# A change to a kernel

A Trainium2 kernel in raw Bass. Each change is traced through the code before it is run; then its result is given, and at the end why.

## The inputs

From the reference program:

~~~python
kernel_name = 'mk_xattn_ffn_d2_seqx_r8_6b52ad'
~~~

The reference program's inputs, by name, type and shape:

~~~text
x: float32 [8, 128, 512]
ctx_4096: float32 [8, 128, 512]
L0_xattn_Wt: float32 [128, 128]
L0_xattn_Wp: float32 [128, 128]
L0_xattn_Wg: float32 [128, 128]
L0_xattn_Wz: float32 [128, 16]
L0_xattn_gn_w: float32 [128]
L0_xattn_gn_b: float32 [128]
L0_ffn_weight_q: float32 [512, 512]
L0_ffn_fp8_scales: float32 [2048]
L0_ffn_bias: float32 [512]
L1_xattn_Wq: float32 [1536, 512]
L1_xattn_Wk: float32 [384, 512]
L1_xattn_Wv: float32 [384, 512]
L1_xattn_Wo: float32 [512, 1536]
L1_ffn_kernel: float32 [512, 512]
L1_ffn_bias: float32 [512]
~~~

## The kernel

This version passes the check below. Parts that the changes do not touch are left out, as marked.

~~~python
from contextlib import ExitStack
import concourse.bass as bass
from concourse import mybir
F32 = mybir.dt.float32
F32R = mybir.dt.float32r
BF16 = mybir.dt.bfloat16
ALU = mybir.AluOpType
ACT = mybir.ActivationFunctionType
AX = mybir.AxisListType
P = 128
B = 8
D = 512
KC = D // P
GROUPS = 8
GROUP = P // GROUPS
H, KV, HD = 16, 4, 96
G = H // KV
HQ, HKV = H * HD, KV * HD
S = 2 * P
EPS = 1e-5
SCALE = HD ** -0.5
BOUND8, BOUND16 = 127.0, 32767.0
MAGIC = 1.5 * 2.0 ** 23
PASS = 4
PASSES = B // PASS
Q_COL = 0
KV_COL = Q_COL + KC * HQ
O_COL = KV_COL + KC * 2 * HKV
W_COLS = O_COL + HQ // P * D
UNIT = 1024
UNITS = W_COLS // UNIT
KERNEL_AFTER = 9
GN_BANK = 7
KMAX_BANK, KSCALE_BANK = 2, 3
HI, LO = 0, 1
def upto(b, per, k):
    return b * per + k
def wait_apart(eng, sem, count, passed):
    eng.wait_ge(sem, count)
    eng.sem_inc(passed, 1)
class Steps:
    def __init__(self, eng, sem, b, per):
        self.eng, self.sem, self.b, self.per, self.k = eng, sem, b, per, 0
    def done(self, ins):
        self.k += 1
        ins.then_inc(self.sem, 1)
    def settle(self):
        self.eng.wait_ge(self.sem, self.k if self.per is None else upto(self.b, self.per, self.k))
    def settle_apart(self, passed):
        wait_apart(self.eng, self.sem, upto(self.b, self.per, self.k), passed)
    def end(self):
        assert self.k == self.per, (self.k, self.per)
def products(nc, out, pairs):
    last = None
    n = len(pairs)
    for i, ((lh, ll), (rh, rl)) in enumerate(pairs):
        nc.tensor.matmul(out, lh, rh, start=(i == 0), stop=False)
        nc.tensor.matmul(out, lh, rl, start=False, stop=False)
        last = nc.tensor.matmul(out, ll, rh, start=False, stop=(i == n - 1))
    return last
def build(nc, x, ctx, ctx_t, consts, l0_w, wz_t, gn, ffn_w, ffn_scales, ffn_bias, weights,
          kernel_w, kernel_bias, out):
    with ExitStack() as stack:
        def sb(name, shape, dt, where=stack):
            return where.enter_context(nc.sbuf_tensor(name, shape, dt))
        def sem(name, where=stack):
            return where.enter_context(nc.semaphore(name))
        x2_dram = nc.dram_tensor("x2_scratch", [B * P, D], F32, kind="Internal").ap()
# ... lines 69 to 77 left out
        psum = stack.enter_context(nc.psum_tensor("psum", [P, 8, D], F32))
# ... lines 79 to 82 left out
def phase1(nc, sb_in, sem_in, psum, x, ctx, consts, l0_w, wz_t, gn, ffn_w, ffn_scales, ffn_bias,
           weights, kernel_w, kernel_bias, x2_dram, w_raw, w_split, ident, ident16, kernel_q, kernel_scale,
           bias_q):
    with ExitStack() as stack:
        def sb(name, shape, dt=F32):
            return sb_in(name, shape, dt, stack)
        def sem(name):
            return sem_in(name, stack)
# ... lines 91 to 136 left out
        def group(i):
            return range(i * PASS, (i + 1) * PASS)
        def unit_on_dve(u):
            return int(u % 3 == 2)
        def unit_low(eng, e, u):
            eng.wait_ge(unit_hi, u + 1)
            low, raw, high = (w[:, u * UNIT:(u + 1) * UNIT] for w in (w_split[LO], w_raw, w_split[HI]))
            e.tensor_tensor(low, raw, high.bitcast(F32), ALU.subtract)\
                .then_inc(unit_lo[unit_on_dve(u)], 1)
        with nc.Block() as block:
            @block.sync
            def _(sp):
                def rows_in(dst, src, i, arrived):
                    for b in group(i):
                        sp.dma_start(dst[:, b, :], src[b * P:(b + 1) * P, :]).then_inc(arrived[b], 16)
# ... lines 152 to 191 left out
                def ln_root(i, sem_in_, sem_out):
                    pool.wait_ge(sem_in_, i + 1)
                    inverse_root(rstd, mv[:, i * PASS:(i + 1) * PASS, 1], i, sem_out)
                def gn_root(i):
                    pool.wait_ge(gvar_ready, i + 1)
                    inverse_root(gn_t, gvar[:, i * PASS:(i + 1) * PASS], i, gn_rstd)
                def sums(i):
                    for b in group(i):
                        pool.wait_ge(ln0_done, b + 1)
                        pool.wait_ge(c_in[b], 16)
                        nc.gpsimd.tensor_tensor(xs[:, b, :], xs[:, b, :], cs[:, b, :], ALU.add)\
                            .then_inc(sum_done, 1)
                def biases(i):
                    for b in group(i):
                        pool.wait_ge(ln1_done, b + 1)
                        nc.gpsimd.tensor_tensor(xs[:, b, :], xs[:, b, :], ffn_bias_sb[:], ALU.add)\
                            .then_inc(bias_done, 1)
                def units(first, last):
                    for u in range(first, last):
                        if not unit_on_dve(u):
                            unit_low(pool, nc.gpsimd, u)
# ... lines 213 to 228 left out
            @block.scalar
            def _(act):
                def units(first, last):
                    for u in range(first, last):
                        act.wait_ge(unit_in[u], 16)
                        cols = slice(u * UNIT, (u + 1) * UNIT)
                        nc.scalar.copy(w_split[HI][:, cols], w_raw[:, cols]).then_inc(unit_hi, 1)
                def p_copy(i):
                    for b in group(i):
                        act.wait_ge(p_mm, b + 1)
                        nc.scalar.copy(t[:, b, :], psum[:, b % PASS, :]).then_inc(p_out, 1)
                def z_copy(i):
                    for b in group(i):
                        act.wait_ge(z_mm, b + 1)
                        act.wait_ge(weighed, b + 1)
                        nc.scalar.copy(t[:, b, :], psum[:, b % PASS, :]).then_inc(z_out, 1)
                def y_normal(i):
                    act.wait_ge(gn_done, 2 * i + 2)
                    for b in group(i):
                        nc.scalar.activation(t[:, b, :], t[:, b, :], ACT.Identity, bias=gn_t[:, b:b + 1],
                                             scale=gn_s[:, b:b + 1]).then_inc(y_out, 1)
                def ln_t_copy(first, last):
                    for b in range(first, last):
                        act.wait_ge(ln_t_mm, b + 1)
                        if b >= 2:
                            act.wait_ge(ffn_mm, b - 1)
                        nc.scalar.copy(ln_t[:, b % 2], psum[:, b % 2, :].rearrange("p (k t) -> p k t", k=KC))\
                            .then_inc(ln_t_out, 1)
                act.wait_ge(wzt_mm, 1)
                nc.scalar.copy(wzt_sb[:], psum[:, 7, 0:P]).then_inc(wzt_out, 1)
                p_copy(0)
                z_copy(0)
                p_copy(1)
                y_normal(0)
                z_copy(1)
                act.wait_ge(const_in, 32)
                nc.scalar.copy(ident16[:], ident[:]).then_inc(ident16_made, 1)
                units(0, 2)
                y_normal(1)
# ... lines 268 to 281 left out
            def _(v):
                s = Steps(v, step, 0, None)
                def columns(i):
                    return slice(i * PASS, (i + 1) * PASS)
# ... lines 286 to 299 left out
                def normalise(i, sem_in_, sem_out):
                    v.wait_ge(sem_in_, i + 1)
                    for b in group(i):
                        nc.vector.tensor_scalar(t[:, b, :], xs[:, b, :], mv[:, b, 0:1], rstd[:, b:b + 1],
                                                ALU.subtract, ALU.mult).then_inc(sem_out, 1)
# ... lines 305 to 313 left out
                def z_moments(i):
                    moments(i, t, lambda b: v.wait_ge(z_out, b + 1))
                    aggregate(i, None)
                    nc.vector.tensor_copy(gn_in[:, i, 1, :], mv[:, columns(i), 0]).then_inc(gn_ready, 1)
# ... lines 318 to 330 left out
                def group_variance(i):
                    at = columns(i)
                    v.wait_ge(dev_mm, i + 1)
                    nc.vector.scalar_tensor_tensor(gvar[:, at], psum[:, GN_BANK, 2 * PASS:3 * PASS], 1.0 / GROUP,
                                                   gn_s[:, at], ALU.mult, ALU.mult).then_inc(gvar_ready, 1)
# ... lines 336 to 361 left out
                def units(first, last):
                    for u in range(first, last):
                        if unit_on_dve(u):
                            unit_low(v, nc.vector, u)
# ... lines 366 to 374 left out
                def kernel_maxima():
                    v.wait_ge(kernel_in, 16)
                    nc.vector.tensor_reduce(k_max, k_raw.rearrange("p k n -> p n k"), AX.X, ALU.max,
                                            apply_absolute_value=True).then_inc(kmax_ready, 1)
# ... lines 379 to 409 left out
                for i in range(PASSES):
                    moments(i, xs, lambda b: v.wait_ge(x_in[b], 16))
                    aggregate(i, ln0_mv)
                    normalise(i, ln0_rstd, ln0_done)
# ... lines 414 to 443 left out
                def context_weights():
                    pe.wait_ge(l0_in, 16)
                    pe.wait_ge(wz_in, 16 * GROUPS)
                    nc.tensor.matmul(psum[:, 7, 0:P], l0_sb[:, 2, :], wz_blocks[:], start=True, stop=True)\
                        .then_inc(wzt_mm, 1)
# ... lines 449 to 464 left out
                def z(i):
                    for b in group(i):
                        pe.wait_ge(p_out, b + 1)
                        nc.tensor.matmul(psum[:, b % PASS, :], wzt_sb[:], cs[:, b, :], start=True, stop=True)\
                            .then_inc(z_mm, 1)
# ... lines 470 to 477 left out
                def deviation_sums(i):
                    pe.wait_ge(dev_ready, i + 1)
                    nc.tensor.matmul(psum[:, GN_BANK, 2 * PASS:3 * PASS], group_ones[:],
                                     dev[:, i * PASS:(i + 1) * PASS], start=True, stop=True).then_inc(dev_mm, 1)
                def transpose(b):
                    pe.wait_ge(ln1_done, b + 1)
                    if b >= 2:
                        pe.wait_ge(ln_t_out, b - 1)
                    for k in range(KC):
                        ins = nc.tensor.transpose(psum[:, b % 2, k * P:(k + 1) * P],
                                                  t[:, b, k * P:(k + 1) * P], ident[:])
                    ins.then_inc(ln_t_mm, 1)
# ... lines 490 to 503 left out
                def kernel_spread():
                    pe.wait_ge(diag_ready, 1)
                    for n in range(2):
                        nc.tensor.matmul(psum[:, (KSCALE_BANK, KMAX_BANK)[n], :], k_ones, k_diag[:, n, :],
                                         start=True, stop=True).then_inc(spread, 1)
# ... lines 509 to 540 left out
def phase2(nc, sb_in, sem_in, psum, ctx_t, x2_dram, out, w_split, ident, ident16, kernel_q,
           kernel_scale, bias_q):
    with ExitStack() as stack:
        def sb(name, shape, dt=F32):
            return sb_in(name, shape, dt, stack)
        def sem(name):
            return sem_in(name, stack)
        def weight(col, k, cols, start, width):
            at = col + k * cols + start
            return [w_split[p][:, at:at + width] for p in (HI, LO)]
        hid = sb("hid", [P, 2, KC, S], F32R)
        ctx_raw = sb("ctx_raw", [P, KC, P])
# ... lines 553 to 556 left out
        xq_t = sb("xq_t", [P, KC, P], BF16)
        q_t = sb("q_t", [HD, 2, H, P], F32R)
        k_t = sb("k_t", [HD, 2, KV, S], F32R)
        val = sb("val", [P, 2, 2, HKV], F32R)
        probs = sb("probs", [P, 2, G * S])
        q_sb = probs[:].rearrange("p a n -> p (a n)")[:, 0:HQ]
        p_t = sb("p_t", [P, 2, 2, G * P], F32R)
        o_t = sb("o_t", [P, 2, KV * 3, P], F32R)
        o_move = sb("o_move", [HD, 2, P], F32R)
        neg_max = sb("neg_max", [P, 2, G])
        rsum = sb("rsum", [P, 2, G])
        rinv = sb("rinv", [P, 2, G])
        stats = sb("stats2", [P, 2, 6])
        mv = sb("mv2", [P, 2, 2])
        rstd = sb("rstd2", [P, 2])
        small = sb("small2", [P, 8])
        minus_half, var_eps = sb("minus_half2", [P, 1]), sb("var_eps2", [P, 2])
        pool_passed, dve_passed, sp_passed = sem("pool_passed2"), sem("dve_passed2"), sem("sp_passed")
        pool_ready, lat_eps, c_eps = sem("pool_ready"), sem("lat_eps"), sem("c_eps")
        ctx_in, x2n_in, x2c_in, moved, stored = (
            sem("ctx_in"), sem("x2n_in"), sem("x2c_in"), sem("moved"), sem("stored"))
        lat_step, lat_rstd, c_rstd, c_step = sem("lat_step"), sem("lat_rstd"), sem("c_rstd"), sem("c_step")
        ctx_hi, ctx_lo, lat_mm, lat_hi, lat_lo = (
            sem("ctx_hi"), sem("ctx_lo"), sem("lat_mm"), sem("lat_hi"), sem("lat_lo"))
        v_mm, v_hi, v_lo = sem("v_mm"), sem("v_hi"), sem("v_lo")
        q_mm, q_out, qt_mm, qt_hi, qt_lo = sem("q_mm"), sem("q_out"), sem("qt_mm"), sem("qt_hi"), sem("qt_lo")
        kt_mm, kt_hi, kt_lo = sem("kt_mm"), sem("kt_hi"), sem("kt_lo")
        s_mm, max_done, exp_done, inv_done, scaled = (
            sem("s_mm"), sem("max_done"), sem("exp_done"), sem("inv_done"), sem("scaled"))
        pt_mm, pt_hi, pt_lo = sem("pt_mm"), sem("pt_hi"), sem("pt_lo")
        pv_mm, o_hi, o_lo = sem("pv_mm"), sem("o_hi"), sem("o_lo")
        wo_mm, x3_done, xq_done, xqt_mm, xqt_out, y_mm, y_biased, out_step, out_done = (
            sem("wo_mm"), sem("x3_done"), sem("xq_done"), sem("xqt_mm"), sem("xqt_out"), sem("y_mm"),
            sem("y_biased"), sem("out_step"), sem("out_done"))
        S_BANK = [2, 0]
        PT_BANK = [4, 5]
        PV_BANK, WO_BANK = 6, 7
        LAT_BANK = 7
        Q_BANK = [4, 5, 6]
        QT_BANK = [0, 1, 4, 5]
        KT_BANK = [7, 4]
        V_BANK = 6
        def scores(g):
            return psum[:, S_BANK[g % 2]:S_BANK[g % 2] + 2, :].rearrange("p a (h s) -> p (a h) s", s=S)
        DOUBLE = 16 * 3 * KV
        C_STEPS, SCALED_STEP = 14, 10
        with nc.Block() as block:
            @block.sync
            def _(sp):
                def load_next(n, row):
                    sp.dma_start(x2_next[:], x2_dram[bass.ds(row, P), :]).then_inc(x2n_in, 16)
                    sp.dma_start(ctx_raw[:], ctx_t[bass.ds(n, 1), :, :].rearrange("b (k p) t -> p (b k) t", p=P))\
                        .then_inc(ctx_in, 16)
                def move(b, g):
                    sp.wait_ge(o_lo, upto(b, KV, g + 1))
                    for c in range(3):
                        sp.dma_start(o_t[HD:P, :, 3 * g + c, :].bitcast(F32),
                                     o_move[32 * c:32 * c + 32, :, :].bitcast(F32)).then_inc(moved, 16)
                def store(b, row):
                    sp.wait_ge(out_done, b + 1)
                    sp.dma_start(out[bass.ds(row, P), :], x2_cur[:]).then_inc(stored, 16)
                    wait_apart(sp, stored, upto(b, 16, 16), sp_passed)
                def batch(b, last, f):
                    def row(n):
                        return n * P if isinstance(n, int) else sp.snap(n * P)
                    this = row(b)
                    before = None if last is None else row(last)
                    following = None if f is None else row(f)
                    move(b, 0)
                    move(b, 1)
                    if f is not None:
                        sp.wait_ge(lat_mm, b + 2)
                        sp.wait_ge(ctx_lo, b + 2)
                        load_next(f, following)
                    if last is not None:
                        store(last, before)
                    sp.dma_start(x2_cur[:], x2_dram[bass.ds(this, P), :]).then_inc(x2c_in, 16)
                    move(b, 2)
                    move(b, 3)
# ... lines 636 to 655 left out
                def latent_root(n):
                    wait_apart(pool, lat_step, upto(n, 3, 2), pool_passed)
                    inverse_root(n, 0, lat_eps, lat_rstd)
                def ctx_low(n):
                    pool.wait_ge(ctx_hi, n + 1)
                    nc.gpsimd.tensor_tensor(hid[:, LO, :, 0:P], ctx_raw[:], hid[:, HI, :, 0:P].bitcast(F32),
                                            ALU.subtract).then_inc(ctx_lo, 1)
                def dense_root(b):
                    wait_apart(pool, c_step, upto(b, C_STEPS, 2), pool_passed)
                    inverse_root(b, 1, c_eps, c_rstd)
                def dense_biased(b):
                    pool.wait_ge(c_step, upto(b, C_STEPS, SCALED_STEP))
                    nc.gpsimd.tensor_tensor(work[:], work[:], bias_q[:], ALU.add).then_inc(y_biased, 1)
# ... lines 669 to 680 left out
                def project(b, f):
                    if f is not None:
                        latent_root(f)
                    if b is not None:
                        dense_root(b)
                        dense_biased(b)
                    if f is not None:
                        ctx_low(f)
                    if b is not None:
                        quantise_out(b)
# ... lines 691 to 698 left out
            def _(act):
                def ctx_high(n):
                    if not isinstance(n, int) or n >= 1:
                        act.wait_ge(v_mm, upto(n, 2, 0))
                    act.wait_ge(ctx_in, upto(n, 16, 16))
                    nc.scalar.copy(hid[:, HI, :, 0:P], ctx_raw[:]).then_inc(ctx_hi, 1)
                def lat_high(n):
                    act.wait_ge(lat_mm, n + 1)
                    nc.scalar.copy(hid[:, HI, :, P:S], psum[:, LAT_BANK, :].rearrange("p (k t) -> p k t", k=KC))\
                        .then_inc(lat_hi, 1)
                def v_high(n, c):
                    act.wait_ge(v_mm, upto(n, 2, c + 1))
                    nc.scalar.copy(val[:, HI, c, :], psum[:, V_BANK, 0:HKV]).then_inc(v_hi, 1)
                def exps(b, g):
                    act.wait_ge(max_done, upto(b, KV, g + 1))
                    if g >= 2:
                        act.wait_ge(pt_mm, upto(b, 2 * KV, 2 * g - 2))
                    for h in range(G):
                        ins = nc.scalar.activation(
                            probs[:, g % 2, h * S:(h + 1) * S], scores(g)[:, h, :], ACT.Exp,
                            bias=neg_max[:, g % 2, h:h + 1], accum_out=rsum[:, g % 2, h:h + 1])
                    ins.then_inc(exp_done, 1)
                def pt_high(b, g):
                    for c in range(2):
                        act.wait_ge(pt_mm, upto(b, 2 * KV, 2 * g + c + 1))
                        if g >= 1:
                            act.wait_ge(pv_mm, upto(b, KV, g))
                        nc.scalar.copy(p_t[:, HI, c, :], psum[:, PT_BANK[c], :]).then_inc(pt_hi, 1)
                def o_high(b, g):
                    act.wait_ge(pv_mm, upto(b, KV, g + 1))
                    if g >= 1:
                        act.wait_ge(moved, upto(b, DOUBLE, 48 * g))
                    nc.scalar.copy(o_t[0:HD, HI, 3 * g:3 * g + 3, :],
                                   psum[0:HD, PV_BANK, 0:3 * P].rearrange("p (h t) -> p h t", h=3))
                    nc.scalar.copy(o_move[:, HI, :], psum[0:HD, PV_BANK, 3 * P:4 * P]).then_inc(o_hi, 1)
                def heads(b, n):
                    pt_high(b, 0)
                    exps(b, 2)
                    exps(b, 3)
                    o_high(b, 0)
                    pt_high(b, 1)
                    if n is not None:
                        kt_high(n, 0)
                    o_high(b, 1)
                    pt_high(b, 2)
                    o_high(b, 2)
                    pt_high(b, 3)
                    o_high(b, 3)
                def q_copy(n, j):
                    act.wait_ge(q_mm, upto(n, 3, j + 1))
                    nc.scalar.mul(q_sb[:, j * D:(j + 1) * D], psum[:, Q_BANK[j], :], SCALE).then_inc(q_out, 1)
                def kt_high(n, j):
                    act.wait_ge(kt_mm, upto(n, 2, j + 1))
                    nc.scalar.copy(k_t[:, HI, 2 * j:2 * j + 2, :],
                                   psum[0:HD, KT_BANK[j], :].rearrange("p (h s) -> p h s", h=2)).then_inc(kt_hi, 1)
                def qt_high(n, g):
                    act.wait_ge(qt_mm, upto(n, KV, g + 1))
                    nc.scalar.copy(q_t[:, HI, G * g:G * g + G, :],
                                   psum[0:HD, QT_BANK[g], :].rearrange("p (h t) -> p h t", h=G)).then_inc(qt_hi, 1)
                def quantised(b):
                    act.wait_ge(xqt_mm, b + 1)
                    nc.scalar.copy(xq_t[:], psum[:, WO_BANK, :].bitcast(BF16)[:, 0:D].rearrange(
                        "p (k t) -> p k t", k=KC)).then_inc(xqt_out, 1)
                def project(n, b, f):
                    q_copy(n, 0)
                    q_copy(n, 1)
                    qt_high(n, 0)
                    q_copy(n, 2)
                    qt_high(n, 1)
                    qt_high(n, 2)
                    qt_high(n, 3)
                    v_high(n, 0)
                    if b is not None:
                        quantised(b)
                    exps(n, 0)
                    exps(n, 1)
                    kt_high(n, 1)
                    v_high(n, 1)
                    if f is not None:
                        ctx_high(f)
                        lat_high(f)
                ctx_high(0)
                lat_high(0)
                kt_high(0, 0)
                project(0, None, 1)
                with act.Fori(0, B - 2) as b:
                    heads(b, b + 1)
                    project(b + 1, b, b + 2)
                heads(B - 2, B - 1)
                project(B - 1, B - 2, None)
                heads(B - 1, None)
                quantised(B - 1)
            @block.vector
            def _(v):
                def lat_moments(n):
                    v.wait_ge(x2n_in, upto(n, 16, 16))
                    nc.vector.bn_stats(stats[:, 0, :], x2_next[:]).then_inc(lat_step, 1)
                    wait_apart(v, lat_step, upto(n, 3, 1), dve_passed)
                    nc.vector.bn_aggr(mv[:, 0, :], stats[:, 0, :]).then_inc(lat_step, 1)
                def lat_normal(n):
                    v.wait_ge(lat_rstd, n + 1)
                    nc.vector.tensor_scalar(x2_next[:], x2_next[:], mv[:, 0, 0:1], rstd[:, 0:1], ALU.subtract,
                                            ALU.mult).then_inc(lat_step, 1)
                def low(dst, src, high, sem_out):
                    nc.vector.tensor_tensor(dst, src, high.bitcast(F32), ALU.subtract).then_inc(sem_out, 1)
                def lat_low(n):
                    v.wait_ge(lat_hi, n + 1)
                    low(hid[:, LO, :, P:S], psum[:, LAT_BANK, :].rearrange("p (k t) -> p k t", k=KC),
                        hid[:, HI, :, P:S], lat_lo)
                def v_low(n, c):
                    v.wait_ge(v_hi, upto(n, 2, c + 1))
                    low(val[:, LO, c, :], psum[:, V_BANK, 0:HKV], val[:, HI, c, :], v_lo)
                def maxima(b, g):
                    v.wait_ge(s_mm, upto(b, KV, g + 1))
                    nc.vector.tensor_reduce(neg_max[:, g % 2, :], scores(g), AX.X, ALU.max, negate=True)\
                        .then_inc(max_done, 1)
                def scale_probs(b, g):
                    v.wait_ge(exp_done, upto(b, KV, g + 1))
                    nc.vector.reciprocal(rinv[:, g % 2, :], rsum[:, g % 2, :]).then_inc(inv_done, 1)
                    v.wait_ge(inv_done, upto(b, KV, g + 1))
                    for h in range(G):
                        at = probs[:, g % 2, h * S:(h + 1) * S]
                        ins = nc.vector.tensor_scalar(at, at, rinv[:, g % 2, h:h + 1], None, ALU.mult)
                    ins.then_inc(scaled, 1)
                def pt_low(b, g):
                    for c in range(2):
                        v.wait_ge(pt_hi, upto(b, 2 * KV, 2 * g + c + 1))
                        low(p_t[:, LO, c, :], psum[:, PT_BANK[c], :], p_t[:, HI, c, :], pt_lo)
                def o_low(b, g):
                    v.wait_ge(o_hi, upto(b, KV, g + 1))
                    nc.vector.tensor_tensor(
                        o_t[0:HD, LO, 3 * g:3 * g + 3, :],
                        psum[0:HD, PV_BANK, 0:3 * P].rearrange("p (h t) -> p h t", h=3),
                        o_t[0:HD, HI, 3 * g:3 * g + 3, :].bitcast(F32), ALU.subtract)
                    low(o_move[:, LO, :], psum[0:HD, PV_BANK, 3 * P:4 * P], o_move[:, HI, :], o_lo)
                def heads(b, n):
                    maxima(b, 2)
                    pt_low(b, 0)
                    maxima(b, 3)
                    scale_probs(b, 2)
                    o_low(b, 0)
                    pt_low(b, 1)
                    scale_probs(b, 3)
                    if n is not None:
                        kt_low(n, 0)
                    o_low(b, 1)
                    pt_low(b, 2)
                    o_low(b, 2)
                    pt_low(b, 3)
                    o_low(b, 3)
                def kt_low(n, j):
                    v.wait_ge(kt_hi, upto(n, 2, j + 1))
                    low(k_t[:, LO, 2 * j:2 * j + 2, :], psum[0:HD, KT_BANK[j], :].rearrange("p (h s) -> p h s", h=2),
                        k_t[:, HI, 2 * j:2 * j + 2, :], kt_lo)
                def qt_low(n, g):
                    v.wait_ge(qt_hi, upto(n, KV, g + 1))
                    low(q_t[:, LO, G * g:G * g + G, :], psum[0:HD, QT_BANK[g], :].rearrange("p (h t) -> p h t", h=G),
                        q_t[:, HI, G * g:G * g + G, :], qt_lo)
                def quantise_in(b, s, meanwhile):
                    v.wait_ge(wo_mm, b + 1)
                    v.wait_ge(x2c_in, upto(b, 16, 16))
                    nc.vector.tensor_tensor(x2_cur[:], psum[:, WO_BANK, :], x2_cur[:], ALU.add).then_inc(x3_done, 1)
                    v.wait_ge(x3_done, b + 1)
                    s.done(nc.vector.bn_stats(stats[:, 1, :], x2_cur[:]))
                    s.settle_apart(dve_passed)
                    s.done(nc.vector.bn_aggr(mv[:, 1, :], stats[:, 1, :]))
                    meanwhile()
                    v.wait_ge(c_rstd, b + 1)
                    s.done(nc.vector.tensor_scalar(work[:], x2_cur[:], mv[:, 1, 0:1], rstd[:, 1:2], ALU.subtract,
                                                   ALU.mult))
                    s.settle()
                    quant_scale(nc, s, work[:], small, 0, BOUND8)
                    s.done(nc.vector.tensor_scalar(work[:], work[:], small[:, 2:3], BOUND8, ALU.mult, ALU.min))
                    s.settle()
                    s.done(nc.vector.tensor_scalar(work[:], work[:], -BOUND8, MAGIC, ALU.max, ALU.add))
                    s.settle()
                    nc.vector.tensor_scalar(xq[:], work[:], MAGIC, None, ALU.subtract).then_inc(xq_done, 1)
                def dense_scaled(b, s):
                    v.wait_ge(y_mm, b + 1)
                    s.done(nc.vector.scalar_tensor_tensor(work[:], psum[:, WO_BANK, :], small[:, 1:2],
                                                          kernel_scale[:], ALU.mult, ALU.mult))
                def scale_out(b, s):
                    v.wait_ge(y_biased, b + 1)
                    quant_scale(nc, s, work[:], small, 4, BOUND8)
                    s.end()
                def project(n, b, f):
                    s = Steps(v, c_step, b, C_STEPS)
                    if f is not None:
                        lat_moments(f)
                        lat_normal(f)
                    if b is not None:
                        quantise_in(b, s, lambda: qt_low(n, 0))
                    else:
                        qt_low(n, 0)
                    for g in range(1, KV):
                        qt_low(n, g)
                    v_low(n, 0)
                    maxima(n, 0)
                    maxima(n, 1)
                    if b is not None:
                        dense_scaled(b, s)
                    scale_probs(n, 0)
                    if b is not None:
                        scale_out(b, s)
                    kt_low(n, 1)
                    scale_probs(n, 1)
                    v_low(n, 1)
                    if f is not None:
                        lat_low(f)
                lat_moments(0)
# ... lines 909 to 913 left out
                    heads(b, b + 1)
                    project(b + 1, b, b + 2)
                heads(B - 2, B - 1)
                project(B - 1, B - 2, None)
                heads(B - 1, None)
                s = Steps(v, c_step, B - 1, C_STEPS)
                quantise_in(B - 1, s, lambda: None)
                dense_scaled(B - 1, s)
                scale_out(B - 1, s)
            @block.tensor
            def _(pe):
                def lat_transpose(n, b):
                    pe.wait_ge(lat_step, upto(n, 3, 3))
                    if b is not None:
                        pe.wait_ge(c_step, upto(b, C_STEPS, SCALED_STEP))
                    for k in range(KC):
                        ins = nc.tensor.transpose(psum[:, LAT_BANK, k * P:(k + 1) * P],
                                                  x2_next[:, k * P:(k + 1) * P], ident[:])
                    ins.then_inc(lat_mm, 1)
                def hidden(k, at, width):
                    return [hid[:, p, k, at:at + width] for p in (HI, LO)]
                def values(n, c):
                    if c == 0:
                        pe.wait_ge(q_out, upto(n, 3, 3))
                    else:
                        pe.wait_ge(v_lo, upto(n, 2, 1))
                    products(nc, psum[:, V_BANK, 0:HKV], [
                        (hidden(k, c * P, P), weight(KV_COL, k, 2 * HKV, HKV, HKV)) for k in range(KC)])\
                        .then_inc(v_mm, 1)
                def queries(n, j):
                    products(nc, psum[:, Q_BANK[j], :], [
                        (hidden(k, P, P), weight(Q_COL, k, HQ, j * D, D)) for k in range(KC)]).then_inc(q_mm, 1)
                def keys(n, j):
                    if j == 0:
                        pe.wait_ge(lat_lo, n + 1)
                        pe.wait_ge(ctx_lo, n + 1)
                    else:
                        pe.wait_ge(qt_lo, upto(n, KV, 3))
                    for h in range(2):
                        ins = products(nc, psum[0:HD, KT_BANK[j], h * S:(h + 1) * S], [
                            (weight(KV_COL, k, 2 * HKV, (2 * j + h) * HD, HD), hidden(k, 0, S))
                            for k in range(KC)])
                    ins.then_inc(kt_mm, 1)
                def query_transpose(n, g):
                    pe.wait_ge(q_out, upto(n, 3, [1, 2, 3, 3][g]))
                    for h in range(G):
                        at = (G * g + h) * HD
                        ins = nc.tensor.transpose(psum[0:HD, QT_BANK[g], h * P:(h + 1) * P], q_sb[:, at:at + HD],
                                                  ident[:])
                    ins.then_inc(qt_mm, 1)
                def head_scores(b, g):
                    pe.wait_ge(qt_lo, upto(b, KV, g + 1))
                    if g % 2 == 0:
                        pe.wait_ge(kt_lo, upto(b, 2, g // 2 + 1))
                    if g >= 2:
                        pe.wait_ge(exp_done, upto(b, KV, g - 1))
                    for h in range(G):
                        ins = products(nc, scores(g)[:, h, :], [
                            ([q_t[:, p, G * g + h, :] for p in (HI, LO)], [k_t[:, p, g, :] for p in (HI, LO)])])
                    ins.then_inc(s_mm, 1)
                def prob_transpose(b, g):
                    pe.wait_ge(scaled, upto(b, KV, g + 1))
                    for c in range(2):
                        if g >= 1:
                            pe.wait_ge(pt_lo, upto(b, 2 * KV, 2 * (g - 1) + c + 1))
                        else:
                            pe.wait_ge([kt_lo, qt_lo][c], upto(b, [2, KV][c], [2, KV][c]))
                        for h in range(G):
                            at = h * S + c * P
                            ins = nc.tensor.transpose(psum[:, PT_BANK[c], h * P:(h + 1) * P],
                                                      probs[:, g % 2, at:at + P], ident[:])
                        ins.then_inc(pt_mm, 1)
                def attend(b, g):
                    pe.wait_ge(pt_lo, upto(b, 2 * KV, 2 * g + 2))
                    if g >= 1:
                        pe.wait_ge(o_lo, upto(b, KV, g))
                    else:
                        pe.wait_ge(v_lo, upto(b, 2, 2))
                    products(nc, psum[0:HD, PV_BANK, :], [
                        ([val[:, p, c, g * HD:(g + 1) * HD] for p in (HI, LO)], [p_t[:, p, c, :] for p in (HI, LO)])
                        for c in range(2)]).then_inc(pv_mm, 1)
                def merge(b, g):
                    pe.wait_ge(moved, upto(b, DOUBLE, 48 * (g + 1)))
                    for c in range(3):
                        oh, ol = [o_t[:, p, 3 * g + c, :] for p in (HI, LO)]
                        wh, wl = weight(O_COL, 3 * g + c, D, 0, D)
                        first, last = g == 0 and c == 0, g == KV - 1 and c == 2
                        nc.tensor.matmul(psum[:, WO_BANK, :], oh, wh, start=first, stop=False)
                        nc.tensor.matmul(psum[:, WO_BANK, :], oh, wl, start=False, stop=False)
                        ins = nc.tensor.matmul(psum[:, WO_BANK, :], ol, wh, start=False, stop=last)
                    if last:
                        ins.then_inc(wo_mm, 1)
                def heads(b, n):
                    head_scores(b, 2)
                    prob_transpose(b, 0)
                    head_scores(b, 3)
                    prob_transpose(b, 1)
                    attend(b, 0)
                    if n is not None:
                        keys(n, 0)
                    prob_transpose(b, 2)
                    attend(b, 1)
                    if n is not None:
                        pe.wait_ge(kt_lo, upto(n, 2, 1))
                    else:
                        pe.wait_ge(c_step, upto(b - 1, C_STEPS, SCALED_STEP))
                    merge(b, 0)
                    prob_transpose(b, 3)
                    attend(b, 2)
                    merge(b, 1)
                    attend(b, 3)
                def dense_transpose(b):
                    pe.wait_ge(xq_done, b + 1)
                    for k in range(KC):
                        ins = nc.tensor.transpose(psum[:, WO_BANK, :].bitcast(BF16)[:, k * P:(k + 1) * P],
                                                  xq[:, k * P:(k + 1) * P], ident16[:])
                    ins.then_inc(xqt_mm, 1)
                def dense(b):
                    pe.wait_ge(xqt_out, b + 1)
                    for k in range(KC):
                        ins = nc.tensor.matmul(psum[:, WO_BANK, :], xq_t[:, k, :], kernel_q[:, k, :], start=(k == 0),
                                               stop=(k == KC - 1))
                    ins.then_inc(y_mm, 1)
                def project(n, b, f):
                    if b is not None:
                        pe.wait_ge(pt_lo, upto(b, 2 * KV, 2 * KV))
                    queries(n, 0)
                    if b is not None:
                        merge(b, 2)
                        merge(b, 3)
                    queries(n, 1)
                    query_transpose(n, 0)
                    if b is not None:
                        pe.wait_ge(o_lo, upto(b, KV, KV))
                    queries(n, 2)
                    for g in range(1, KV):
                        query_transpose(n, g)
                    values(n, 0)
                    head_scores(n, 0)
                    if b is not None:
                        dense_transpose(b)
                    head_scores(n, 1)
                    if b is not None:
                        dense(b)
                    keys(n, 1)
                    values(n, 1)
                    if f is not None:
                        lat_transpose(f, b)
                lat_transpose(0, None)
                keys(0, 0)
                project(0, None, 1)
                with pe.Fori(0, B - 2) as b:
                    heads(b, b + 1)
                    project(b + 1, b, b + 2)
                heads(B - 2, B - 1)
                project(B - 1, B - 2, None)
                heads(B - 1, None)
                merge(B - 1, 2)
                merge(B - 1, 3)
                dense_transpose(B - 1)
                dense(B - 1)
def kernel(x, ctx_4096, L0_xattn_Wt, L0_xattn_Wp, L0_xattn_Wg, L0_xattn_Wz, L0_xattn_gn_w, L0_xattn_gn_b,
# ... lines 1076 to 1080 left out
    def chunks(w):
        return np.asarray(w).reshape(-1, P, w.shape[1])
# ... lines 1083 to 1105 left out
    args = [nc.dram_tensor(f"in_{n}", a.shape, mybir.dt.from_np(a.dtype), kind="ExternalInput").ap()
            for n, a in arrays.items()]
    out = nc.dram_tensor("out_x", (B * P, D), F32, kind="ExternalOutput").ap()
# ... lines 1109 to 1112 left out
~~~

## The check

Each version is built for the chip and then run in the instruction-level simulator with its race detector on. The run must end, and the outputs must be finite and agree with the reference within bounds. A version can fail by a data race, a semaphore race, a deadlock, NaN or inf, wrong values, a read of memory that it has not written, or a refusal by the build. The simulator fills memory that was never written with NaN and refuses most reads of bytes that still belong to an earlier tile. The race detector takes semaphore waits and drains, with what follows from them, as order. Queue order serves between TensorE's matmuls and transposes, except in the row-tile case below; on another engine it does not order a compute instruction's write after an earlier compute instruction's read, whatever the distance. It also counts as data races, when nothing orders them, two engines on one PSUM bank and 32-partition quadrant, reads included; two matmuls from different row tiles of one tiling mode into one bank and quadrant; and two Pool instructions in which different Q7 cores both read or both write the same 16 partitions, the cores being counted from each operand's start partition. A wait on an engine's compute instruction covers its earlier compute instructions. Most reads of SBUF or PSUM bytes last written under another tensor's name are refused, padding included.

## Change 1, to the kernel above

~~~diff
--- before.py
+++ after.py
@@ -562,7 +562,7 @@
         q_sb = probs[:].rearrange("p a n -> p (a n)")[:, 0:HQ]
         p_t = sb("p_t", [P, 2, 2, G * P], F32R)
         o_t = sb("o_t", [P, 2, KV * 3, P], F32R)
-        o_move = sb("o_move", [HD, 2, P], F32R)
+        o_move = sb("o_move", [HD, 2, 2, P], F32R)
         neg_max = sb("neg_max", [P, 2, G])
         rsum = sb("rsum", [P, 2, G])
         rinv = sb("rinv", [P, 2, G])
@@ -592,10 +592,10 @@
         PT_BANK = [4, 5]
         PV_BANK, WO_BANK = 6, 7
         LAT_BANK = 7
-        Q_BANK = [4, 5, 6]
-        QT_BANK = [0, 1, 4, 5]
-        KT_BANK = [7, 4]
-        V_BANK = 6
+        Q_BANK = [2, 3, 0]
+        QT_BANK = [4, 5, 1, 6]
+        KT_BANK = [7, 5]
+        V_BANK = [4, 6]
         def scores(g):
             return psum[:, S_BANK[g % 2]:S_BANK[g % 2] + 2, :].rearrange("p a (h s) -> p (a h) s", s=S)
         DOUBLE = 16 * 3 * KV
@@ -611,7 +611,7 @@
                     sp.wait_ge(o_lo, upto(b, KV, g + 1))
                     for c in range(3):
                         sp.dma_start(o_t[HD:P, :, 3 * g + c, :].bitcast(F32),
-                                     o_move[32 * c:32 * c + 32, :, :].bitcast(F32)).then_inc(moved, 16)
+                                     o_move[32 * c:32 * c + 32, g % 2, :, :].bitcast(F32)).then_inc(moved, 16)
                 def store(b, row):
                     sp.wait_ge(out_done, b + 1)
                     sp.dma_start(out[bass.ds(row, P), :], x2_cur[:]).then_inc(stored, 16)
@@ -708,7 +708,7 @@
                         .then_inc(lat_hi, 1)
                 def v_high(n, c):
                     act.wait_ge(v_mm, upto(n, 2, c + 1))
-                    nc.scalar.copy(val[:, HI, c, :], psum[:, V_BANK, 0:HKV]).then_inc(v_hi, 1)
+                    nc.scalar.copy(val[:, HI, c, :], psum[:, V_BANK[c], 0:HKV]).then_inc(v_hi, 1)
                 def exps(b, g):
                     act.wait_ge(max_done, upto(b, KV, g + 1))
                     if g >= 2:
@@ -726,11 +726,11 @@
                         nc.scalar.copy(p_t[:, HI, c, :], psum[:, PT_BANK[c], :]).then_inc(pt_hi, 1)
                 def o_high(b, g):
                     act.wait_ge(pv_mm, upto(b, KV, g + 1))
-                    if g >= 1:
-                        act.wait_ge(moved, upto(b, DOUBLE, 48 * g))
+                    if g >= 2:
+                        act.wait_ge(moved, upto(b, DOUBLE, 48 * (g - 1)))
                     nc.scalar.copy(o_t[0:HD, HI, 3 * g:3 * g + 3, :],
                                    psum[0:HD, PV_BANK, 0:3 * P].rearrange("p (h t) -> p h t", h=3))
-                    nc.scalar.copy(o_move[:, HI, :], psum[0:HD, PV_BANK, 3 * P:4 * P]).then_inc(o_hi, 1)
+                    nc.scalar.copy(o_move[:, g % 2, HI, :], psum[0:HD, PV_BANK, 3 * P:4 * P]).then_inc(o_hi, 1)
                 def heads(b, n):
                     pt_high(b, 0)
                     exps(b, 2)
@@ -739,10 +739,14 @@
                     pt_high(b, 1)
                     if n is not None:
                         kt_high(n, 0)
+                    pt_high(b, 2)
                     o_high(b, 1)
-                    pt_high(b, 2)
+                    if n is not None:
+                        q_copy(n, 0)
+                    pt_high(b, 3)
                     o_high(b, 2)
-                    pt_high(b, 3)
+                    if n is not None:
+                        q_copy(n, 1)
                     o_high(b, 3)
                 def q_copy(n, j):
                     act.wait_ge(q_mm, upto(n, 3, j + 1))
@@ -760,11 +764,9 @@
                     nc.scalar.copy(xq_t[:], psum[:, WO_BANK, :].bitcast(BF16)[:, 0:D].rearrange(
                         "p (k t) -> p k t", k=KC)).then_inc(xqt_out, 1)
                 def project(n, b, f):
-                    q_copy(n, 0)
-                    q_copy(n, 1)
                     qt_high(n, 0)
+                    qt_high(n, 1)
                     q_copy(n, 2)
-                    qt_high(n, 1)
                     qt_high(n, 2)
                     qt_high(n, 3)
                     v_high(n, 0)
@@ -780,6 +782,8 @@
                 ctx_high(0)
                 lat_high(0)
                 kt_high(0, 0)
+                q_copy(0, 0)
+                q_copy(0, 1)
                 project(0, None, 1)
                 with act.Fori(0, B - 2) as b:
                     heads(b, b + 1)
@@ -807,7 +811,7 @@
                         hid[:, HI, :, P:S], lat_lo)
                 def v_low(n, c):
                     v.wait_ge(v_hi, upto(n, 2, c + 1))
-                    low(val[:, LO, c, :], psum[:, V_BANK, 0:HKV], val[:, HI, c, :], v_lo)
+                    low(val[:, LO, c, :], psum[:, V_BANK[c], 0:HKV], val[:, HI, c, :], v_lo)
                 def maxima(b, g):
                     v.wait_ge(s_mm, upto(b, KV, g + 1))
                     nc.vector.tensor_reduce(neg_max[:, g % 2, :], scores(g), AX.X, ALU.max, negate=True)\
@@ -830,7 +834,7 @@
                         o_t[0:HD, LO, 3 * g:3 * g + 3, :],
                         psum[0:HD, PV_BANK, 0:3 * P].rearrange("p (h t) -> p h t", h=3),
                         o_t[0:HD, HI, 3 * g:3 * g + 3, :].bitcast(F32), ALU.subtract)
-                    low(o_move[:, LO, :], psum[0:HD, PV_BANK, 3 * P:4 * P], o_move[:, HI, :], o_lo)
+                    low(o_move[:, g % 2, LO, :], psum[0:HD, PV_BANK, 3 * P:4 * P], o_move[:, g % 2, HI, :], o_lo)
                 def heads(b, n):
                     maxima(b, 2)
                     pt_low(b, 0)
@@ -841,10 +845,10 @@
                     scale_probs(b, 3)
                     if n is not None:
                         kt_low(n, 0)
+                    pt_low(b, 2)
                     o_low(b, 1)
-                    pt_low(b, 2)
+                    pt_low(b, 3)
                     o_low(b, 2)
-                    pt_low(b, 3)
                     o_low(b, 3)
                 def kt_low(n, j):
                     v.wait_ge(kt_hi, upto(n, 2, j + 1))
@@ -854,7 +858,7 @@
                     v.wait_ge(qt_hi, upto(n, KV, g + 1))
                     low(q_t[:, LO, G * g:G * g + G, :], psum[0:HD, QT_BANK[g], :].rearrange("p (h t) -> p h t", h=G),
                         q_t[:, HI, G * g:G * g + G, :], qt_lo)
-                def quantise_in(b, s, meanwhile):
+                def quantise_in(b, s):
                     v.wait_ge(wo_mm, b + 1)
                     v.wait_ge(x2c_in, upto(b, 16, 16))
                     nc.vector.tensor_tensor(x2_cur[:], psum[:, WO_BANK, :], x2_cur[:], ALU.add).then_inc(x3_done, 1)
@@ -862,7 +866,6 @@
                     s.done(nc.vector.bn_stats(stats[:, 1, :], x2_cur[:]))
                     s.settle_apart(dve_passed)
                     s.done(nc.vector.bn_aggr(mv[:, 1, :], stats[:, 1, :]))
-                    meanwhile()
                     v.wait_ge(c_rstd, b + 1)
                     s.done(nc.vector.tensor_scalar(work[:], x2_cur[:], mv[:, 1, 0:1], rstd[:, 1:2], ALU.subtract,
                                                    ALU.mult))
@@ -886,12 +889,12 @@
                     if f is not None:
                         lat_moments(f)
                         lat_normal(f)
+                    qt_low(n, 0)
+                    qt_low(n, 1)
                     if b is not None:
-                        quantise_in(b, s, lambda: qt_low(n, 0))
-                    else:
-                        qt_low(n, 0)
-                    for g in range(1, KV):
-                        qt_low(n, g)
+                        quantise_in(b, s)
+                    qt_low(n, 2)
+                    qt_low(n, 3)
                     v_low(n, 0)
                     maxima(n, 0)
                     maxima(n, 1)
@@ -917,7 +920,7 @@
                 project(B - 1, B - 2, None)
                 heads(B - 1, None)
                 s = Steps(v, c_step, B - 1, C_STEPS)
-                quantise_in(B - 1, s, lambda: None)
+                quantise_in(B - 1, s)
                 dense_scaled(B - 1, s)
                 scale_out(B - 1, s)
             @block.tensor
@@ -933,14 +936,13 @@
                 def hidden(k, at, width):
                     return [hid[:, p, k, at:at + width] for p in (HI, LO)]
                 def values(n, c):
-                    if c == 0:
-                        pe.wait_ge(q_out, upto(n, 3, 3))
-                    else:
-                        pe.wait_ge(v_lo, upto(n, 2, 1))
-                    products(nc, psum[:, V_BANK, 0:HKV], [
+                    pe.wait_ge(qt_lo, upto(n, KV, [1, 4][c]))
+                    products(nc, psum[:, V_BANK[c], 0:HKV], [
                         (hidden(k, c * P, P), weight(KV_COL, k, 2 * HKV, HKV, HKV)) for k in range(KC)])\
                         .then_inc(v_mm, 1)
-                def queries(n, j):
+                def queries(n, j, b):
+                    if b is not None:
+                        pe.wait_ge(exp_done, upto(b, KV, [3, 3, 4][j]))
                     products(nc, psum[:, Q_BANK[j], :], [
                         (hidden(k, P, P), weight(Q_COL, k, HQ, j * D, D)) for k in range(KC)]).then_inc(q_mm, 1)
                 def keys(n, j):
@@ -948,21 +950,25 @@
                         pe.wait_ge(lat_lo, n + 1)
                         pe.wait_ge(ctx_lo, n + 1)
                     else:
-                        pe.wait_ge(qt_lo, upto(n, KV, 3))
+                        pe.wait_ge(qt_lo, upto(n, KV, 2))
                     for h in range(2):
                         ins = products(nc, psum[0:HD, KT_BANK[j], h * S:(h + 1) * S], [
                             (weight(KV_COL, k, 2 * HKV, (2 * j + h) * HD, HD), hidden(k, 0, S))
                             for k in range(KC)])
                     ins.then_inc(kt_mm, 1)
-                def query_transpose(n, g):
+                def query_transpose(n, g, b):
                     pe.wait_ge(q_out, upto(n, 3, [1, 2, 3, 3][g]))
+                    if b is not None and g <= 1:
+                        pe.wait_ge(pt_lo, upto(b, 2 * KV, 2 * KV))
+                    elif b is not None and g == 3:
+                        pe.wait_ge(o_lo, upto(b, KV, KV))
                     for h in range(G):
                         at = (G * g + h) * HD
                         ins = nc.tensor.transpose(psum[0:HD, QT_BANK[g], h * P:(h + 1) * P], q_sb[:, at:at + HD],
                                                   ident[:])
                     ins.then_inc(qt_mm, 1)
                 def head_scores(b, g):
-                    pe.wait_ge(qt_lo, upto(b, KV, g + 1))
+                    pe.wait_ge(qt_lo, upto(b, KV, [1, 3, 3, 4][g]))
                     if g % 2 == 0:
                         pe.wait_ge(kt_lo, upto(b, 2, g // 2 + 1))
                     if g >= 2:
@@ -977,7 +983,7 @@
                         if g >= 1:
                             pe.wait_ge(pt_lo, upto(b, 2 * KV, 2 * (g - 1) + c + 1))
                         else:
-                            pe.wait_ge([kt_lo, qt_lo][c], upto(b, [2, KV][c], [2, KV][c]))
+                            pe.wait_ge([v_lo, kt_lo][c], upto(b, 2, [1, 2][c]))
                         for h in range(G):
                             at = h * S + c * P
                             ins = nc.tensor.transpose(psum[:, PT_BANK[c], h * P:(h + 1) * P],
@@ -993,8 +999,8 @@
                         ([val[:, p, c, g * HD:(g + 1) * HD] for p in (HI, LO)], [p_t[:, p, c, :] for p in (HI, LO)])
                         for c in range(2)]).then_inc(pv_mm, 1)
                 def merge(b, g):
-                    pe.wait_ge(moved, upto(b, DOUBLE, 48 * (g + 1)))
                     for c in range(3):
+                        pe.wait_ge(moved, upto(b, DOUBLE, 48 * g + 16 * (c + 1)))
                         oh, ol = [o_t[:, p, 3 * g + c, :] for p in (HI, LO)]
                         wh, wl = weight(O_COL, 3 * g + c, D, 0, D)
                         first, last = g == 0 and c == 0, g == KV - 1 and c == 2
@@ -1014,13 +1020,16 @@
                     prob_transpose(b, 2)
                     attend(b, 1)
                     if n is not None:
-                        pe.wait_ge(kt_lo, upto(n, 2, 1))
+                        queries(n, 0, b)
                     else:
                         pe.wait_ge(c_step, upto(b - 1, C_STEPS, SCALED_STEP))
-                    merge(b, 0)
+                        merge(b, 0)
                     prob_transpose(b, 3)
                     attend(b, 2)
-                    merge(b, 1)
+                    if n is not None:
+                        queries(n, 1, b)
+                    else:
+                        merge(b, 1)
                     attend(b, 3)
                 def dense_transpose(b):
                     pe.wait_ge(xq_done, b + 1)
@@ -1035,19 +1044,18 @@
                                                stop=(k == KC - 1))
                     ins.then_inc(y_mm, 1)
                 def project(n, b, f):
+                    query_transpose(n, 0, b)
                     if b is not None:
-                        pe.wait_ge(pt_lo, upto(b, 2 * KV, 2 * KV))
-                    queries(n, 0)
+                        pe.wait_ge(kt_lo, upto(n, 2, 1))
+                        merge(b, 0)
+                        merge(b, 1)
+                    query_transpose(n, 1, b)
                     if b is not None:
                         merge(b, 2)
                         merge(b, 3)
-                    queries(n, 1)
-                    query_transpose(n, 0)
-                    if b is not None:
-                        pe.wait_ge(o_lo, upto(b, KV, KV))
-                    queries(n, 2)
-                    for g in range(1, KV):
-                        query_transpose(n, g)
+                    queries(n, 2, b)
+                    query_transpose(n, 2, b)
+                    query_transpose(n, 3, b)
                     values(n, 0)
                     head_scores(n, 0)
                     if b is not None:
@@ -1061,6 +1069,8 @@
                         lat_transpose(f, b)
                 lat_transpose(0, None)
                 keys(0, 0)
+                queries(0, 0, None)
+                queries(0, 1, None)
                 project(0, None, 1)
                 with pe.Fori(0, B - 2) as b:
                     heads(b, b + 1)
~~~

### Trace

1. The hunks, in order.
- `o_move` grows to `[HD, 2, 2, P]`: 1 KiB more per partition.
- Banks: `Q_BANK = [2, 3, 0]`, `QT_BANK = [4, 5, 1, 6]`, `KT_BANK = [7, 5]`, `V_BANK = [4, 6]`.
- `move` reads `o_move[..., g % 2, ...]`; semaphore `moved`.
- `v_high` and `v_low` index `V_BANK[c]`.
- `o_high` waits `48 * (g - 1)` from g = 2 and writes slot g % 2; `o_low` follows it.
- ACT and DVE `heads` reorder `pt_*` ahead of `o_*`; ACT gains `q_copy(n, 0)` and `q_copy(n, 1)`.
- ACT `project` loses those two copies; the prologue gains them.
- DVE `quantise_in` loses `meanwhile`; `qt_low` 0 and 1 precede it.
- PE: new waits in `values`, `queries`, `keys`, `query_transpose`, `head_scores` and `prob_transpose`; `merge` waits for each c; queries move into `heads`, merges 0 and 1 into `project`.

2. Score banks. `scores(2)` occupies banks 2 and 3, `scores(3)` banks 0 and 1. `queries(n, 0, b)` and `queries(n, 1, b)` write banks 2 and 3 after `exp_done` reaches 4b+3, which follows `exps(b, 2)` and, through `max_done`, `maxima(b, 2)`. `queries(n, 2, b)` writes bank 0 after 4b+4. Bank 1, for `query_transpose(n, 2)`, is covered by that same wait, already taken on PE.

3. Does `head_scores(n, 0)` overwrite bank 3 before `q_copy(n, 1)` has read it? Its own `qt_lo` wait is only 4n+1, which implies `q_out` of one copy. However, PE earlier passed `pe.wait_ge(q_out, upto(n, 3, 3))` in `query_transpose(n, 2)`, so all three copies are complete. `head_scores(n, 1)` writes banks 0 and 1 and waits for `qt_lo` 4n+3, which covers bank 1's reader `qt_low(n, 2)`. The query data are ready too: group 1 needs only count 2.

4. Banks 4, 5 and 6. `query_transpose(n, 0)` and `(n, 1)` wait for `pt_lo` 8b+8, so both probability banks are drained. `values(n, 0)` takes bank 4 after `qt_lo` 4n+1; `keys(n, 1)` takes bank 5 after 4n+2; `values(n, 1)` takes bank 6 after 4n+4. `query_transpose(n, 3)` waits for `o_lo` 4b+4 before bank 6. In the next heads, `prob_transpose(n, 0)` waits for `v_lo` 2n+1 on bank 4 and `kt_lo` 2n+2 on bank 5. `attend(n, 0)` waits for `v_lo` 2n+2 on bank 6. Each low pass follows its high pass, so both readers are finished.

5. The alias `q_sb` over `probs`. `q_copy(n, 0)` and `q_copy(n, 1)` write slot 0 in the middle of `heads`. ACT has by then passed `pt_high(b, 2)`, with `pt_mm` 8b+6, so both transposes of group 2 have read the slot. `q_copy(n, 2)` writes part of slot 1 after `pt_high(b, 3)` took `pt_mm` 8b+8. Later `exps(n, 0)` follows `qt_high(n, 3)`, hence all query transposes. No overlap remains.

6. Bank 7. `keys(n, 0)` writes it in `heads`; `pe.wait_ge(kt_lo, upto(n, 2, 1))` stands before `merge(b, 0)` in `project`. The accumulation runs through merges 0 to 3 with query transposes only to other banks between them. With n None, the old `c_step` wait remains before `merge(b, 0)`.

7. Can the new order deadlock? On ACT, `pt_high(b, 2)` needs `pv_mm` 4b+2, from `attend(b, 1)`, which needs `pt_lo` 8b+4 and `o_lo` 4b+1: both precede. `attend(b, 2)` needs `pt_lo` 8b+6 and `o_lo` 4b+2; DVE runs `pt_low(b, 2)`, then `o_low(b, 1)`. `pt_high(b, 3)` needs `attend(b, 2)`, and `q_copy(n, 0)` before it needs queries issued before `prob_transpose(b, 3)`. On DVE, `quantise_in` comes after `qt_low` 0 and 1; PE reaches merges 2 and 3 after only `query_transpose(n, 1)`. The printed waits form no cycle.

8. The `moved` semaphore in batch 0. `move(0, 0)` waits for `o_lo` 1 and starts three DMAs, each `.then_inc(moved, 16)`. `move(0, 1)` waits for `o_lo` 2 and starts three more. What makes `o_lo` 2 wait for the first three? Formerly `o_high(0, 1)` waited `moved` 48. Now the condition is `if g >= 2`, so `o_high(0, 1)` has no `moved` wait; `o_low(0, 1)` follows `o_hi` alone. PE takes no `moved` wait before `project` either, where n is not None. SP's `move` itself waits only on `o_lo`. Up to six DMAs are therefore in flight on one semaphore.

9. The consumer. `o_high(0, 2)` waits `upto(0, 192, 48)` = 48 and then overwrites slot 0 of `o_move`, which `move(0, 0)` reads. The count 48 could be 32 from the first group plus 16 from the second, or other partial sums, as each DMA's 16 increments come from engines that finish independently. The Trainium skill's DMA page says completion is not FIFO per issuing engine, and that two in-flight DMAs sharing a semaphore let a threshold pass before the earlier one has landed. The wait can thus be met by different increments, and the source slot may be overwritten under a pending read.

10. Does another wait close this? ACT before `o_high(0, 2)` waits on `pv_mm`, `pt_mm` and `q_mm`. None follows from completion of `move(0, 0)`, since `merge(0, 0)` now comes after `heads(0, 1)` on PE. SP issues both moves with no wait on `moved` between. The gap stays open.

11. The same fault in `merge`. `pe.wait_ge(moved, upto(b, DOUBLE, 48 * g + 16 * (c + 1)))` for g = 0, c = 0 asks for 16, while `move(b, 0)` issues three DMAs back to back. Sixteen increments may come from the second or third, so the threshold does not identify its transfer. By `project(b+1, b, ...)`, ACT may have imposed 96 before `o_high(b, 3)`, but PE's merge waits need not depend on it, and the last two groups remain open: thresholds such as 112 and 160 lie inside groups whose DMAs overlap. The passing arrangement took the count only in whole groups of 48, each group beginning after the former had reached its total.

12. Remaining places. `o_t` has separate columns per g, and the next batch's `o_high` follows `pv_mm` issued after all merges, whose final wait is the full 192. `hid` is rewritten only after `v_mm` of both values, which follow all queries on PE. The source view `o_move[32*c:32*c+32, g % 2, :, :]` steps partitions only in dim 0. `inverse_root` and `quantise_out` are left out and not needed here.

13. Weighing. Banks, alias and ordering of the engines close. What stays open is `moved`: a partial count over concurrent DMAs, first at the `o_high(0, 2)` wait for 48 or the `merge` wait for 16, in the first trip. The possible data overwrite of `o_move` comes from the same ambiguous wait, so the semaphore race should be met first. The residual chance of passing is that DMAs of one queue are treated as completing in order.

Verdict before the run: it fails with a semaphore race (chance of passing: 10 in 100).

### Result

The version failed with a semaphore race.

~~~text
SemaphoreRace: Activation (I-1171) waits for semaphore $189 moved >= 48, which can be met by SP (I-785) (incremented it to 16), SP (I-786) (incremented it to 32), SP (I-787) (incremented it to 48) and also by SP (I-789) (incremented it to 64), SP (I-790) (incremented it to 80), SP (I-791) (incremented it to 96): on hardware the wait may pass after either.
~~~

## Trying a fix

Steps 8 and 9 found it: SP I-785 to I-787 are `move(0, 0)`, I-789 to I-791 `move(0, 1)`, and Activation I-1171 is the 48 wait in `o_high(0, 2)`. Step 11's `merge` thresholds share it. Each slot and chunk needs its own semaphore, preserving both slots and chunk waits.

~~~diff
--- before.py
+++ after.py
@@ -574,6 +574,7 @@
         pool_passed, dve_passed, sp_passed = sem("pool_passed2"), sem("dve_passed2"), sem("sp_passed")
         pool_ready, lat_eps, c_eps = sem("pool_ready"), sem("lat_eps"), sem("c_eps")
-        ctx_in, x2n_in, x2c_in, moved, stored = (
-            sem("ctx_in"), sem("x2n_in"), sem("x2c_in"), sem("moved"), sem("stored"))
+        ctx_in, x2n_in, x2c_in, stored = (
+            sem("ctx_in"), sem("x2n_in"), sem("x2c_in"), sem("stored"))
+        moved = [[sem(f"moved_{a}_{c}") for c in range(3)] for a in range(2)]
         lat_step, lat_rstd, c_rstd, c_step = sem("lat_step"), sem("lat_rstd"), sem("c_rstd"), sem("c_step")
         ctx_hi, ctx_lo, lat_mm, lat_hi, lat_lo = (
@@ -599,5 +600,5 @@
         def scores(g):
             return psum[:, S_BANK[g % 2]:S_BANK[g % 2] + 2, :].rearrange("p a (h s) -> p (a h) s", s=S)
-        DOUBLE = 16 * 3 * KV
+        DOUBLE = 16 * KV // 2
         C_STEPS, SCALED_STEP = 14, 10
         with nc.Block() as block:
@@ -612,5 +613,6 @@
                     for c in range(3):
                         sp.dma_start(o_t[HD:P, :, 3 * g + c, :].bitcast(F32),
-                                     o_move[32 * c:32 * c + 32, g % 2, :, :].bitcast(F32)).then_inc(moved, 16)
+                                     o_move[32 * c:32 * c + 32, g % 2, :, :].bitcast(F32))\
+                            .then_inc(moved[g % 2][c], 16)
                 def store(b, row):
                     sp.wait_ge(out_done, b + 1)
@@ -728,5 +730,6 @@
                     act.wait_ge(pv_mm, upto(b, KV, g + 1))
                     if g >= 2:
-                        act.wait_ge(moved, upto(b, DOUBLE, 48 * (g - 1)))
+                        for c in range(3):
+                            act.wait_ge(moved[g % 2][c], upto(b, DOUBLE, 16 * (g // 2)))
                     nc.scalar.copy(o_t[0:HD, HI, 3 * g:3 * g + 3, :],
                                    psum[0:HD, PV_BANK, 0:3 * P].rearrange("p (h t) -> p h t", h=3))
@@ -1001,5 +1004,5 @@
                 def merge(b, g):
                     for c in range(3):
-                        pe.wait_ge(moved, upto(b, DOUBLE, 48 * g + 16 * (c + 1)))
+                        pe.wait_ge(moved[g % 2][c], upto(b, DOUBLE, 16 * (g // 2 + 1)))
                         oh, ol = [o_t[:, p, 3 * g + c, :] for p in (HI, LO)]
                         wh, wl = weight(O_COL, 3 * g + c, D, 0, D)
~~~

Each semaphore now has one transfer outstanding: group g + 2 starts only after `o_high` has waited for group g's three chunks, and the next batch follows all merges through `pv_mm`. Each count rises by 32 per batch. The new risks are five more semaphores and a left-out use of `moved` or `DOUBLE`. The bank changes could still hide a second fault, but their printed waits close, so passing is likely. Chance of passing: 85 in 100.

The patched version passed the check.

The pass confirms the cure: with six semaphores, each threshold has one set of increments that can meet it, and no second fault shows in the check. The patched version was not run on a chip. Both slots, the overlap of two groups and the wait for each chunk in `merge` remain. No run tested the `merge` hunk alone. The feared left-out use of `moved` or `DOUBLE` did not show.

## Why change 1 failed

The rule is in the message, and the Trainium skill's DMA page agrees: two DMAs in flight on one semaphore can satisfy a wait early.

Before the change, the wait of `48 * g` in `o_high` from g = 1 kept each set of three in a batch alone, and `merge` took only whole sets.

A run on a chip could give wrong values: `o_high` may overwrite `o_move` under a pending read, or `merge` may read `o_t` before it lands (not run).

The trace in hindsight. Steps 8 and 9 decided it, and both hold. Step 10's list of earlier waits is incomplete, since ACT also waits on `max_done` and `kt_mm`, but neither depends on these DMAs finishing. Step 3 understates one wait: `qt_lo` 4n+1 follows `qt_high(n, 0)`, which stands after `q_copy(n, 1)` on ACT, so it already implies two copies; the conclusion stands.

Step 11's values recount: 16 at g = 0, c = 0; 112 at g = 2; 160 at g = 3. Its second place, in `merge`, follows from the code but is not named by the message. Step 13 is wrong that the `merge` wait for 16 could be the first place in the first trip: there `merge(0, 0)` comes after `attend(0, 3)`, whose wait for `o_lo` 3 follows the 48 wait of `o_high(0, 2)`. The patched version keeps the banks, the alias and the PE order of steps 2 to 7 and 12, so its pass settles those doubts for the checker only.

To carry over. When a buffer is doubled and a wait on its DMAs is moved one use later, count how many DMAs can be in flight on the shared semaphore; a threshold short of the total of all the DMAs that may be in flight on it does not show that any one of them has landed.
